# A change to a kernel

A Trainium2 kernel in raw Bass. Each change is traced through the code before it is run; then its result is given, and at the end why.

## The inputs

The reference program's inputs, by name, type and shape:

~~~text
x: float32 [2048, 128]
adj: float32 [2048, 2048]
L0_gnn_W: float32 [128, 128]
L0_gnn_bias: float32 [128]
L0_gnn_b: float32 [1]
L0_ffn_gate_w: float32 [128, 16]
L0_ffn_gate_b: float32 [16]
L0_ffn_w1: float32 [16, 128, 256]
L0_ffn_w2: float32 [16, 128, 256]
L0_ffn_w3: float32 [16, 256, 128]
L1_gnn_W1: float32 [64, 128]
L1_gnn_W2: float32 [64, 64]
L1_gnn_W3: float32 [64, 128]
L1_gnn_U1: float32 [2, 128, 128]
L1_gnn_U2: float32 [2, 128, 128]
L1_gnn_ln_g: float32 [128]
L1_gnn_ln_b: float32 [128]
L1_ffn_Wr: float32 [128, 8]
L1_ffn_br: float32 [8]
L1_ffn_W1: float32 [8, 128, 256]
L1_ffn_b1: float32 [8, 256]
L1_ffn_W2: float32 [8, 256, 128]
L1_ffn_b2: float32 [8, 128]
L1_ffn_gamma: float32 [128]
L1_ffn_beta: float32 [128]
~~~

## The kernel

This version passes the check below. Parts that the changes do not touch are left out, as marked.

~~~python
import math
from contextlib import ExitStack
import concourse.bass as bass
from concourse import mybir
ALU = mybir.AluOpType
ACT = mybir.ActivationFunctionType
F32 = mybir.dt.float32
BF16 = mybir.dt.bfloat16
I32 = mybir.dt.int32
U32 = mybir.dt.uint32
AX_X = mybir.AxisListType.X
P = 128
N = 2048
D = 128
NT = N // P
CH = 512
NC = N // CH
TPC = CH // P
# ... lines 19 to 39 left out
def build(nc, x, adj, L0_gnn_W, L0_gnn_bias, L0_gnn_b, L0_ffn_gate_w, L0_ffn_gate_b, L0_ffn_w1,
# ... lines 41 to 43 left out
    with ExitStack() as ctx:
# ... lines 45 to 49 left out
        big = sb("big", [P, 16384])
        res = sb("res", [P, NT, D])
        xn = sb("xn", [P, NT, D])
        xnT = sb("xnT", [P, N])
# ... lines 54 to 59 left out
        ident = sb("ident", [P, P])
        identb = sb("identb", [P, P], BF16)
        ones = sb("ones", [P, P])
        hacc = sb("hacc", [P, NT, D])
        xa2 = sb("xa2", [P, NT, D])
# ... lines 65 to 67 left out
        bank = ctx.enter_context(nc.psum_tensor("bank", [P, 8, CH], F32))
# ... lines 69 to 87 left out
        def inv_std(ch, ts=slice(0, NT)):
            inv_root(ch, rstd[:, ts], var[:, ts], newt[:, ts])
        def mean_var(ch, ts=slice(0, NT), eps=LN_EPS):
# ... lines 91 to 143 left out
        NB = 4
# ... lines 145 to 595 left out
                def take_xT(m):
                    act.wait_ge(t_done, m + 1)
                    if m >= 2:
                        act.wait_ge(h_done, m - 1)
                    nc.scalar.activation(xsT[:, m % 2, :], bank[:, m % 2, 0:SB], ACT.Copy).then_inc(t_out, 1)
# ... lines 601 to 695 left out
                def turn_x(c):
                    for i in range(TPC):
                        t = c * TPC + i
                        pe.wait_ge(x_done, c * TPC + TPC)
                        mm = nc.tensor.transpose(bank[:, 4 + c % 2, i * P:(i + 1) * P], res[:, t, :], ident[:, :])
                    mm.then_inc(xT_done, 1)
# ... lines 702 to 817 left out
        TOP_P = 0.9
        G = 2
        NG = NT // G
        GW = G * P
        NSEG = (8, 16)
        ROUNDS = (4, 5)
# ... lines 824 to 827 left out
        FIRST = -6.0
# ... lines 829 to 831 left out
        (prob, mk, MT) = carve(2 * G * N, G * N, NT * GW)
        prob = prob.rearrange("p (b s n) -> p b s n", b=2, s=G)
        mk = mk.rearrange("p (s n) -> p s n", s=G)
# ... lines 835 to 838 left out
        ranks = MT[:, 0:N]
        r1s = MT[:, 0:2 * CH].rearrange("p (b n) -> p b n", b=2)
# ... lines 841 to 850 stand in the diff
        cand = sb("cand", [P, 2, G, 64])
        cand1 = cand[:, :, :, :].rearrange("p b s n -> p (b s n)").rearrange("p (s n) -> p s n", s=G)
        top = sb("top", [P, G, 8 * max(ROUNDS)])
        cum = sb("cum", [P, G, 8 * max(ROUNDS)])
        rm8 = sb("rm8", [P, 8])
        negm = sb("negm", [P, 2, G])
        Z = sb("Z", [P, 2, G])
        st = sb("st", [P, 16, G])
        (T_, TB, F_, GE, Q_, FH, V_, SM, LO, HI, THETA, EX, EM, MH, DH) = range(15)
        bt = sb("bt", [P, 13, G])
        (B_R1, B_S1, B_R2, B_S2, B_T2, B_TB, B_TB1, B_TG, B_Y, B_B, B_C, B_U, B_V) = range(13)
        first = sb("first", [P, 1])
# ... lines 863 to 867 left out
        rinv = sb("rinv", [P, NT])
        negb = sb("negb", [P, P], BF16)
        lng = sb("lng", [P, D])
        any4i = sb("any4i", [P, 2 * NG], I32)
        def S(k):
            return st[:, k, :]
        def S1(k, s):
            return st[:, k, s:s + 1]
        def names(prefix, *n):
            return [sem(prefix + "_" + x) for x in n]
        (c_ld, c_ldg, c_wt, c_wt_out, c_xn, c_xT, c_xT_v, c_xT_a, c_kk, c_kk_v, c_kk_a, c_qq, c_qq_v, c_qq_a, c_id,
         c_resb, cch_v) = names(
# ... lines 880 to 899 stand in the diff
# ... lines 900 to 902 left out
        ED, HD = L1_ffn_W1.shape[0], L1_ffn_W1.shape[2]
        HCD = HD // P
# ... lines 905 to 910 left out
        wr, brb = hacc[:, ED + 4, 0:ED], hacc[:, ED + 4, ED:2 * ED]
        r8 = hacc[:, ED + 5, 0:80].rearrange("p (k e) -> p k e", k=10)
        meanb = hacc[:, ED + 6, :]
        hid = prob[:, 0, :, :].rearrange("p s n -> p (s n)").rearrange("p (b u n) -> p b u n", b=2, u=2 * HCD)
# ... lines 915 to 920 left out
        (LG, MX, EX8, RW, LD, M8, SC) = range(7)
# ... lines 922 to 930 stand in the diff
        def chunk_of(ap, c):
            return ap[:, c * CH:(c + 1) * CH]
        def tile_of(ap, t):
            return ap[:, t * P:(t + 1) * P]
        with nc.Block() as block:
# ... lines 936 to 966 left out
            def _(pool):
# ... lines 968 to 981 left out
                def B(k, s):
                    return bt[:, k, s:s + 1]
                def BI(k, s):
                    return bt[:, k, s:s + 1].bitcast(I32)
# ... lines 986 to 992 stand in the diff
                    nc.gpsimd.tensor_scalar(B(B_TG, s), BI(B_TG, s), 1.0 / SLOPE, None, ALU.mult)
# ... lines 994 to 998 left out
                    nc.gpsimd.tensor_scalar(B(B_V, s), B(B_U, s), ONE, ONE - 9.5 * OCTAVE, ALU.min, ALU.max)
                    nc.gpsimd.tensor_scalar(BI(B_T2, s), B(B_U, s), ONE, ONE - 9.5 * OCTAVE, ALU.min, ALU.max
# ... lines 1001 to 1007 stand in the diff
                    nc.gpsimd.tensor_scalar(B(B_C, s), B(B_C, s), -1.0, N + 0.5, ALU.mult, ALU.add)
# ... lines 1009 to 1032 left out
            def _(dve):
# ... lines 1034 to 1036 left out
                def op(ins):
                    ch.mark(ins)
                    return ch.n
# ... lines 1040 to 1045 left out
                def take_xT(n, c):
                    dve.wait_ge(c_xT, n * NC + c + 1)
                    nc.vector.tensor_copy(chunk_of(xnT, c), bank[:, c, :]).then_inc(c_xT_v, 1)
                def take_kk(n, c):
                    dve.wait_ge(c_kk, n * NC + c + 1)
                    nc.vector.tensor_copy(chunk_of(kk, c), bank[:, KB[n][c], :]).then_inc(c_kk_v, 1)
# ... lines 1052 to 1064 left out
                def rest(q):
                    dve.wait_ge(ab_part, 2 * q + 2)
                    nc.vector.tensor_tensor(rows4(r1s[:, q % 2, :]), ab_of(q)[:, :, 1, :], parts[:, 0, q * TPC:(q + 1) * TPC, :],
                                            ALU.subtract
                                            ).then_inc(ab_rest, 1)
                def third(q):
                    dve.wait_ge(ab_mid, q + 1)
                    dve.wait_ge(ab_rest, q + 1)
                    nc.vector.tensor_tensor(flat_parts(2, q), r1s[:, q % 2, :], flat_parts(1, q), ALU.subtract
                                            ).then_inc(ab_fin, 1)
# ... lines 1075 to 1131 left out
                def add_pv(g):
# ... lines 1133 to 1137 left out
                    for s in range(G):
                        nc.vector.scalar_tensor_tensor(
                            out=h[:, g * G + s, :], in0=bank[:, 7, s * P:(s + 1) * P],
# ... lines 1141 to 1147 stand in the diff
                        t = g * G + s
                        nc.vector.scalar_tensor_tensor(out=h[:, t, :], in0=bank[:, 4, s * P:(s + 1) * P],
                                                       scalar=rinv[:, t:t + 1], in1=h[:, t, :], op0=ALU.mult,
                                                       op1=ALU.add).then_inc(rx_added, 1)
# ... lines 1152 to 1161 stand in the diff
                    for s in range(G):
                        op(nc.vector.bn_stats(stats[:, g * G + s, :], h[:, g * G + s, :]))
                def group(n, g):
                    b, gg = g % 2, n * NG + g
# ... lines 1166 to 1178 stand in the diff
                            if s:
# ... lines 1180 to 1185 left out
                                vc = op(nc.vector.max(cg[:, s, 8 * j:8 * j + 8], lowg[:, j * SEG:(j + 1) * SEG]))
# ... lines 1187 to 1198 stand in the diff
                        for s in range(G):
                            since(out_of[s])
                            got[s] = op(nc.vector.max(top[:, s, 8 * r:8 * r + 8], cand2[:, s, :] if n and r else cg[:, s, :]))
                        if r + 1 < ROUNDS[n]:
                            for s in range(G):
                                since(got[s])
# ... lines 1205 to 1210 stand in the diff
                        v = op(nc.vector.tensor_tensor_scan(cum[:, s, 0:R8], ones[:, 0:R8], top[:, s, 0:R8],
# ... lines 1212 to 1216 left out
                    v = op(nc.vector.scalar_tensor_tensor(out=TV, in0=cum[:, :, 0:R8], scalar=4.0, in1=top[:, :, 0:R8],
# ... lines 1218 to 1225 stand in the diff
                        if n and RXG[k] == g:
                            add_rx(k)
                    if n:
# ... lines 1229 to 1243 left out
                        for s in range(G):
# ... lines 1245 to 1247 left out
                            since(f[s])
# ... lines 1249 to 1254 stand in the diff
                    for s in range(G):
# ... lines 1256 to 1261 left out
                    nc.vector.scalar_tensor_tensor(out=fl[:, 0:G], in0=Z[:, b, :], scalar=TOP_P * (1 - SLACK),
                                                   in1=S(SM), op0=ALU.mult, op1=ALU.is_gt).then_inc(flags_up, 1)
                    v = op(nc.vector.tensor_tensor(S(F_), S(SM), S(V_), ALU.subtract))
# ... lines 1265 to 1276 stand in the diff
                            if RXG[k] == g:
                                add_rx(k)
                    dve.wait_ge(flags_sum, gg + 1)
# ... lines 1280 to 1290 left out
                    nc.vector.reciprocal(fsc[:, b, :], S(EM)).then_inc(f_ready, 1)
                row_max(0, 0, 0)
                take_qq(0, 2)
                rest(0)
# ... lines 1295 to 1305 stand in the diff
                dve.wait_ge(c_xT, n * NC + NC)
                nc.vector.tensor_copy(xnT[:, N - CH:N - GW], bank[:, LAST[0], 0:GW]).then_inc(c_xT_v, 1)
                dve.wait_ge(c_kk, n * NC + NC)
                nc.vector.tensor_copy(kk[:, N - CH:N - GW], bank[:, LAST[0], 0:GW]).then_inc(c_kk_v, 1)
# ... lines 1310 to 1315 left out
                    return bank[:, b, :].rearrange("p (t d) -> p t d", t=TPC)
# ... lines 1317 to 1335 stand in the diff
                dve.wait_ge(tq_done, 2 * NG * 4 * G)
# ... lines 1337 to 1361 left out
                dve.wait_ge(d_xT_out, NC + 1)
# ... lines 1363 to 1369 stand in the diff
                dve.wait_ge(d_ex, 1)
# ... lines 1371 to 1377 left out
                nc.vector.tensor_scalar(one[3], r8[:, MX, 0:1], -1.0, None, ALU.mult).then_inc(d_nm, 1)
                dve.wait_ge(d_ex, 2)
                ch.link(nc.vector.reciprocal(one[5], one[4]))
# ... lines 1381 to 1387 stand in the diff
                for k in range(2):
                    nc.vector.tensor_copy(dw1[:, k, :], w1all[:, es[k], :].rearrange("p a h -> p (a h)")
                                          ).then_inc(d_w1, 1)
# ... lines 1391 to 1397 stand in the diff
                for k in range(2):
                    nc.vector.tensor_scalar(dw2s[:, k, :, :].rearrange("p c d -> p (c d)"),
                                            w2all[:, es[k], :].rearrange("p a h -> p (a h)"), one[8 + k], None, ALU.mult
                                            ).then_inc(d_w2, 1)
# ... lines 1402 to 1427 left out
            def _(act):
# ... lines 1429 to 1438 left out
                nc.scalar.activation(wqq[:, :].rearrange("p (r k) -> p r k", r=2),
# ... lines 1440 to 1446 stand in the diff
                def take_qq(n, c):
                    act.wait_ge(c_qq, n * NC + c + 1)
                    nc.scalar.activation(chunk_of(qq, c), bank[:, QB[n][c], :], ACT.Copy).then_inc(c_qq_a, 1)
# ... lines 1450 to 1455 left out
                def exp(n, g, s):
                    b, gg = g % 2, n * NG + g
                    act.wait_ge(nm_ready, gg * G + s + 1)
# ... lines 1459 to 1465 stand in the diff
                    b, gg = g % 2, NG + g
                    act.wait_ge(p_ready, gg * G + s + 1)
                    if k:
                        act.wait_ge(found, 4 * g + (s if g else 2 * s) + 1)
                        t = bt[:, B_T2, s:s + 1]
                    else:
# ... lines 1472 to 1482 stand in the diff
                    act.wait_ge(tq_done, gg * 4 * G + k + 1)
                    if k == 0 and gg:
                        act.wait_ge(pv_done, G * gg)
                    nc.scalar.activation(MT[:, 4 * q:4 * q + 4, s * P:(s + 1) * P],
                                         bank[:, 5 + q % 2, :].rearrange("p (j i) -> p j i", j=4),
                                         ACT.Copy).then_inc(mt_out, 1)
                def take_ab(q):
                    act.wait_ge(ab_done, q + 1)
                    nc.scalar.activation(hacc[:, q * TPC:(q + 1) * TPC, :], ab_of(q)[:, :, 0, :], ACT.Copy
                                         ).then_inc(ab_part, 1)
                    nc.scalar.activation(parts[:, 0, q * TPC:(q + 1) * TPC, :], ab_of(q)[:, :, 1, :], ACT.Copy
                                         ).then_inc(ab_part, 1)
                def second(q):
                    act.wait_ge(ab_rest, q + 1)
                    nc.scalar.activation(parts[:, 1, q * TPC:(q + 1) * TPC, :].rearrange("p t d -> p (t d)"),
# ... lines 1498 to 1509 stand in the diff
                    for s in range(G):
                        nc.scalar.activation(xa2[:, g * G + s, :], bank[:, 7, s * P:(s + 1) * P], ACT.Copy,
                                             scale=fsc[:, g % 2, s:s + 1]).then_inc(xa_out, 1)
# ... lines 1513 to 1515 left out
                second(0)
# ... lines 1517 to 1543 stand in the diff
                nc.scalar.activation(kk[:, N - GW:N], bank[:, LAST[1], 0:GW], ACT.Copy).then_inc(c_kk_a, 1)
                def take_u(p):
                    act.wait_ge(u_done, 2 * p + 2)
                    nc.scalar.activation(xa2[:, p * TPC:(p + 1) * TPC, :],
# ... lines 1548 to 1586 stand in the diff
                                         accum_out=sums4[:, i:i + 1]).then_inc(d_xT_out, 1)
                act.wait_ge(d_nm, 1)
                nc.scalar.activation(r8[:, EX8, :], r8[:, LG, :], ACT.Exp, bias=one[0], accum_out=one[1]
                                     ).then_inc(d_ex, 1)
# ... lines 1591 to 1598 stand in the diff
                        v = c * 2 * HCD + u
                        act.wait_ge(d_h, v + 1)
                        if u == 0 and c >= 2:
                            act.wait_ge(d_y, c - 1)
                        nc.scalar.activation(hid[:, c % 2, u, :], bank[:, v % 4, :], ACT.Gelu,
                                             bias=db1[:, u // HCD, u % HCD:u % HCD + 1]).then_inc(d_hid, 1)
            @block.tensor
            def _(pe):
# ... lines 1607 to 1612 left out
                pe.wait_ge(c_wt_out, 2)
# ... lines 1614 to 1624 stand in the diff
                                     ).then_inc(c_kk, 1)
                def make_qq(n, c):
                    nc.tensor.matmul(bank[:, QB[n][c], :], wqq[:, :], chunk_of(xnT, c), start=True, stop=True
                                     ).then_inc(c_qq, 1)
                def logits(n, g, s, ready=None):
# ... lines 1630 to 1639 left out
                def rx_tile(b, i, t):
                    for jt in range(NT):
                        for k in range(3):
                            mm = nc.tensor.matmul(bank[:, b, i * P:(i + 1) * P], adjT[:, jt, t * P:(t + 1) * P],
                                                  parts[:, k, jt, :], start=(jt == 0 and k == 0),
                                                  stop=(jt == NT - 1 and k == 2))
                    return mm
                def rx_first(u):
# ... lines 1648 to 1664 stand in the diff
                        pe.wait_ge(rx_added, G * g)
                    else:
                        pe.wait_ge(sp_part, 12)
# ... lines 1668 to 1670 left out
                def make_ab(q):
                    if q >= 2:
                        pe.wait_ge(ab_rest, q - 1)
                    b = 4 + 2 * (q % 2)
                    for i in range(TPC):
                        o = (i % 2) * STEPS * D
                        mm = nc.tensor.matmul(bank[:, b + i // 2, o:o + STEPS * D], tile_of(xnT, q * TPC + i),
                                              UT[:, 0:STEPS, :].rearrange("p k d -> p (k d)"), start=True, stop=True)
# ... lines 1679 to 1700 stand in the diff
                def turn_mk(n, g, ks):
                    gg = n * NG + g
# ... lines 1703 to 1713 left out
                def pv(n, g, s):
                    gg = n * NG + g
                    pe.wait_ge(mt_out, gg * 4 * G + 4 * (s + 1))
                    if s == 0:
# ... lines 1718 to 1724 stand in the diff
# ... lines 1725 to 1728 left out
                def flag_sum(gg):
                    pe.wait_ge(flags_up, 2 * (gg + 1))
                    pe.wait_ge(mt_out, gg * 4 * G)
                    if gg == NG:
                        pe.wait_ge(u_act, NC)
                    nc.tensor.matmul(bank[0:1, 5, 0:2 * G], ones[:, 0:1], fl[:, :], start=True, stop=True
                                     ).then_inc(flags_sum, 1)
# ... lines 1736 to 1752 left out
                make_ab(0)
# ... lines 1754 to 1790 stand in the diff
                for i, b in enumerate(LAST):
# ... lines 1792 to 1807 left out
                def u_quad(p):
                    for k in range(2):
# ... lines 1810 to 1819 left out
                        mm.then_inc(u_done, 1)
# ... lines 1821 to 1847 stand in the diff
                    pv(1, g - 1, 0)
# ... lines 1849 to 1854 stand in the diff
                    if g < NG:
                        flag_sum(NG + g)
                for i, (a, e) in enumerate(XS):
                    if i == len(XS) - 1:
                        pe.wait_ge(add_done, NT)
                    for t in range(a, e):
                        pe.wait_ge(d_xn, t + 1)
                        mm = nc.tensor.transpose(bank[:, XB[i], (t - a) * P:(t - a + 1) * P], h[:, t, :], ident[:, :])
                    mm.then_inc(d_xT, 1)
# ... lines 1864 to 1870 stand in the diff
                        if v >= 4:
                            pe.wait_ge(d_hid, v - 3)
# ... lines 1873 to 1903 left out
~~~

## The check

Each version is built for the chip and then run in the instruction-level simulator with its race detector on. The run must end, and the outputs must be finite and agree with the reference within bounds. A version can fail by a data race, a semaphore race, a deadlock, NaN or inf, wrong values, a read of memory that it has not written, or a refusal by the build. The simulator fills memory that was never written with NaN and refuses most reads of bytes that still belong to an earlier tile. The race detector takes semaphore waits and drains, with what follows from them, as order. Queue order serves between TensorE's matmuls and transposes, except in the row-tile case below; on another engine it does not order a compute instruction's write after an earlier compute instruction's read, whatever the distance. It also counts as data races, when nothing orders them, two engines on one PSUM bank and 32-partition quadrant, reads included; two matmuls from different row tiles of one tiling mode into one bank and quadrant; and two Pool instructions in which different Q7 cores both read or both write the same 16 partitions, the cores being counted from each operand's start partition. A wait on an engine's compute instruction covers its earlier compute instructions. Most reads of SBUF or PSUM bytes last written under another tensor's name are refused, padding included.

## Change 1, to the kernel above

~~~diff
--- before.py
+++ after.py
@@ -841,10 +841,11 @@
         MT = MT.rearrange("p (j i) -> p j i", j=NT)
         low = hacc[:, :, :].rearrange("p t d -> p (t d)")
         h = xn
+        w_ = xnT[:, :].rearrange("p (t d) -> p t d", t=NT)
         I8 = mybir.dt.int8
         waste0 = mk[:, 0, :].bitcast(I8).rearrange("p (s k n) -> p s k n", s=G, k=2)
-        waste1 = xnT[:, :].bitcast(I8).rearrange("p (s k n) -> p s k n", s=G, k=2)
         UT = sb("UT", [P, 2 * STEPS, D])
+        waste1 = UT[:, :, :].rearrange("p k d -> p (k d)").bitcast(I8)
         wkk = small
         wqq = sb("wqq", [P, 2 * DA])
         tv = sb("tv", [P, G, 8 * max(ROUNDS)])
@@ -880,20 +881,19 @@
             "c", "ld", "ldg", "wt", "wt_out", "xn", "xT", "xT_v", "xT_a", "kk", "kk_v", "kk_a", "qq", "qq_v", "qq_a",
             "id", "resb", "ch_v")
         (l_done, nm_ready, p_ready, m_ready, f_ready, flags_up, flags_sum, tq_done, mt_out, pv_done, rx_done, rx_added,
-         xa_out, ab_done, ab_rest, ab_part, ab_mid, ab_fin, w_done, sp_done, sp_part, tried, found, u_done, u_act, u_dve,
-         add_done) = names(
+         xa_out, ab_done, ab_rest, ab_part, ab_mid, ab_fin, w_done, sp_done, sp_part, tried, counted, c_ready, found, u_done, u_act,
+         u_dve, add_done) = names(
             "c", "l_done", "nm_ready", "p_ready", "m_ready", "f_ready", "flags_up", "flags_sum", "tq_done", "mt_out",
             "pv_done", "rx_done", "rx_added", "xa_out", "ab_done", "ab_rest", "ab_part", "ab_mid",
             "ab_fin", "w_done", "sp_done", "sp_part",
-            "tried", "found", "u_done", "u_act", "u_dve", "add_done")
+            "tried", "counted", "c_ready", "found", "u_done", "u_act", "u_dve", "add_done")
         KB = ((4, 5, 6, 7), (0, 1, 2, 3))
         QB = ((0, 4, 5, 6), (0, 4, 5, 6))
         LAST = (3, 7)
         UB = (7, 5, 6)
-        WB = ((6, 4), (4, 7))
-        WT = [(0, 1, 2)] + [(2 + g,) for g in range(1, NG)] + [(10, 11), (12, 13), (14, 15)]
-        WU = [4] * NG + [4, 7, 4]
-        RXG = (2, 2, 3, 3, 4, 4, 5, 5)
+        WB = (4, 6)
+        WU = [4, 4, 7, 4, 7, 4, 4, 4]
+        RXG = (4, 4, 5, 5, 6, 6, 7, 7)
         PV_FIRST = [k + 1 < RXG[k] + k % 2 for k in range(NG)]
         def ab_of(q):
             b = 4 + 2 * (q % 2)
@@ -922,9 +922,9 @@
         idx8 = sb("idx8", [P, 8], U32)
         sums4 = r8[:, 8, 2:2 + NC + 1]
         one = [r8[:, 7 + k // 8, k % 8:k % 8 + 1] for k in range(24)]
-        (d_ld, d_ldw, d_xn, d_xT, d_xT_out, d_meanb, d_lg, d_nm, d_ex, d_top, d_e21, d_w1, d_w2, d_h, d_hid, d_y,
-         d_out, d_store) = names("d", "ld", "ldw", "xn", "xT", "xT_out", "meanb", "lg", "nm", "ex", "top",
-                                 "e21", "w1", "w2", "h", "hid", "y", "out", "store")
+        (d_ld, d_ldw, d_xn, d_xT, d_xT_out, d_meanb, d_nm, d_ex, d_w1, d_w2, d_h, d_hid, d_y,
+         d_out, d_store) = names("d", "ld", "ldw", "xn", "xT", "xT_out", "meanb", "nm", "ex",
+                                 "w1", "w2", "h", "hid", "y", "out", "store")
         FIRST_TILES = (NG - 1) * G
         XS = [(0, 4), (4, 8), (8, 12), (12, FIRST_TILES), (FIRST_TILES, NT)]
         XB = (0, 1, 2, 3, 4)
@@ -986,7 +986,11 @@
                 def after_first(g, s):
                     b = g % 2
                     pool.wait_ge(tried, 4 * g + (s if g else 2 * s) + 1)
-                    nc.gpsimd.tensor_scalar(B(B_Y, s), B(B_S1, s), float(N), 0.5 * 2.0 ** FIRST, ALU.add, ALU.mult)
+                    if g:
+                        nc.gpsimd.tensor_scalar(B(B_Y, s), B(B_S1, s), float(N), 0.5 * 2.0 ** FIRST, ALU.add, ALU.mult)
+                    else:
+                        pool.wait_ge(counted, 2 * s + 1)
+                        nc.gpsimd.tensor_scalar(B(B_Y, s), B(B_S1, s), 2.0 ** FIRST, None, ALU.mult)
                     nc.gpsimd.tensor_scalar(B(B_TG, s), Z[:, b, s:s + 1], 1.0 - TOP_P, None, ALU.mult)
                     pool.drain()
                     nc.gpsimd.tensor_tensor(B(B_B, s), B(B_Y, s), B(B_R1, s), ALU.subtract)
@@ -1001,7 +1005,11 @@
                                             ).then_inc(found, 1)
                 def after_second(g, s):
                     pool.wait_ge(tried, 4 * g + (s + 3 if g else 2 * s + 2))
-                    nc.gpsimd.tensor_scalar(B(B_C, s), B(B_S2, s), float(N), 0.5, ALU.add, ALU.mult)
+                    if g:
+                        nc.gpsimd.tensor_scalar(B(B_C, s), B(B_S2, s), float(N), 0.5, ALU.add, ALU.mult)
+                    else:
+                        pool.wait_ge(counted, 2 * s + 2)
+                        nc.gpsimd.tensor_scalar(B(B_C, s), B(B_S2, s), 1.0, None, ALU.mult)
                     nc.gpsimd.tensor_tensor(B(B_TG, s), B(B_TG, s), B(B_V, s), ALU.add)
                     pool.drain()
                     nc.gpsimd.tensor_tensor(B(B_Y, s), B(B_C, s), B(B_T2, s), ALU.mult)
@@ -1141,7 +1149,7 @@
                             scalar=fsc[:, g % 2, s:s + 1], in1=h[:, g * G + s, :], op0=ALU.mult, op1=ALU.add
                             ).then_inc(add_done, 1)
                 def add_rx(g):
-                    dve.wait_ge(rx_done, len(WT) + g + 1)
+                    dve.wait_ge(rx_done, NG + g + 1)
                     if PV_FIRST[g]:
                         dve.wait_ge(add_done, G * (g + 1))
                     for s in range(G):
@@ -1152,10 +1160,22 @@
                 def take_w(u):
                     dve.wait_ge(rx_done, u + 1)
                     dve.wait_ge(ab_part, 2 * NC)
-                    for i, t in enumerate(WT[u]):
-                        nc.vector.scalar_tensor_tensor(out=hacc[:, t, :], in0=bank[:, WU[u], i * P:(i + 1) * P],
-                                                       scalar=rinv[:, t:t + 1], in1=hacc[:, t, :],
-                                                       op0=ALU.mult, op1=ALU.add).then_inc(w_done, 1)
+                    if u == 1:
+                        dve.wait_ge(u_done, 2 * NC)
+                        dve.wait_ge(w_done, G)
+                        nc.vector.tensor_copy(w_[:, 0:G, :], hacc[:, 0:G, :]).then_inc(w_done, 1)
+                    for s in range(G):
+                        t = G * u + s
+                        nc.vector.scalar_tensor_tensor(out=(w_ if u else hacc)[:, t, :],
+                                                       in0=bank[:, WU[u], s * P:(s + 1) * P], scalar=rinv[:, t:t + 1],
+                                                       in1=hacc[:, t, :], op0=ALU.mult, op1=ALU.add).then_inc(w_done, 1)
+                def count(s, k):
+                    dve.wait_ge(p_ready, NG * G + s + 1)
+                    if k:
+                        dve.wait_ge(found, 2 * s + 1)
+                    nc.vector.tensor_scalar(mk[:, 1, :], prob[:, 0, s, :], bt[:, B_T2, s:s + 1] if k else first[:, 0:1],
+                                            None, ALU.is_lt, ALU.add, accum_out=bt[:, 2 * k + B_S1, s:s + 1]
+                                            ).then_inc(counted, 1)
                 def stats_of(g):
                     dve.wait_ge(add_done, G * (g + 1))
                     dve.wait_ge(rx_added, G * (g + 1))
@@ -1166,13 +1186,16 @@
                     R8 = 8 * ROUNDS[n]
                     SEG = N // NSEG[n]
                     cg = cand1 if n else cand[:, b, :, :]
-                    dve.wait_ge(p_ready, gg * G + G)
+                    if n:
+                        dve.wait_ge(p_ready, gg * G + G)
+                    else:
+                        dve.wait_ge(c_ready, gg * G + G)
                     lowg = low
                     if n and g == 0:
                         lowg = mk[:, 1, :]
-                        dve.wait_ge(tq_done, gg * 4 * G)
+                        dve.wait_ge(counted, 3)
                     if n and g == 1:
-                        dve.wait_ge(sp_done, 12)
+                        dve.wait_ge(w_done, NT - G + 1)
                     if n:
                         for s in range(G):
                             dve.wait_ge(found, 4 * g + (s + 3 if g else 2 * s + 2))
@@ -1187,12 +1210,12 @@
                             if s == 0 and g + 1 < NG:
                                 row_max(n, g + 1, 1)
                             if g == 0:
-                                take_w(NG + 1 + s)
+                                if s == 0:
+                                    count(1, 1)
+                                take_w(1 + s)
                         op(nc.vector.scalar_tensor_tensor(out=S(FH), in0=Z[:, b, :], scalar=1.0 - TOP_P, in1=S(Q_),
                                                           op0=ALU.mult, op1=ALU.subtract))
-                    else:
-                        op(nc.vector.tensor_scalar(S(FH), Z[:, b, :], -TOP_P, None, ALU.mult))
-                    fh = ch.n
+                        fh = ch.n
                     out_of = [ch.n] * G
                     got = [0] * G
                     for r in range(ROUNDS[n]):
@@ -1205,6 +1228,9 @@
                                 left = cand2[:, s, :] if n else cg[:, s, :]
                                 out_of[s] = op(nc.vector.match_replace(left, top[:, s, 8 * r:8 * r + 8],
                                                                        left if r else cg[:, s, :], -1.0))
+                    if n == 0:
+                        dve.wait_ge(p_ready, gg * G + G)
+                        fh = op(nc.vector.tensor_scalar(S(FH), Z[:, b, :], -TOP_P, None, ALU.mult))
                     since(fh)
                     for s in range(G):
                         since(got[s])
@@ -1218,8 +1244,15 @@
                                                           op0=ALU.mult, op1=ALU.add))
                     since(v)
                     vV = op(nc.vector.tensor_reduce(S(V_), TV, AX_X, ALU.min))
+                    if n == 0 and g == 0:
+                        third(1)
+                        for q in range(2, NC):
+                            rest(q)
+                            third(q)
                     if n == 0 and g + 1 < NG:
-                        row_max(n, g + 1, 1)
+                        row_max(n, g + 1, 0)
+                    if n and g < 2:
+                        take_w(6 if g else 3)
                     since(vV)
                     dve.wait_ge(tq_done, gg * 4 * G)
                     for k in range(0, NG, 2):
@@ -1249,6 +1282,8 @@
                             e[s] = op(nc.vector.match_replace(mk[:, s, N // 2 - 1::-1], eq8[:, 0, s, :],
                                                               prob[:, b, s, N // 2 - 1::-1], 0.0))
                         src = mk
+                        if g == 0:
+                            take_w(4)
                     else:
                         src = prob[:, b, :, :]
                         e = [0] * G
@@ -1265,12 +1300,17 @@
                     since(v)
                     nc.vector.scalar_tensor_tensor(out=fl[:, G:2 * G], in0=Z[:, b, :], scalar=TOP_P * (1 + SLACK),
                                                    in1=S(F_), op0=ALU.mult, op1=ALU.is_le).then_inc(flags_up, 1)
-                    if g + 2 < NG:
+                    if n == 0 and g + 1 < NG:
+                        row_max(n, g + 1, 1)
+                    if n and g + 2 < NG:
                         row_max(n, g + 2, 0)
-                    if n == 0:
-                        if g == 0:
-                            dve.wait_ge(c_id, NT + 1)
-                        take_w(g)
+                    if n == 0 and g == 0:
+                        dve.wait_ge(c_id, NT + 1)
+                        take_w(0)
+                    if n and g == 0:
+                        take_w(5)
+                    if n and g == 1:
+                        take_w(7)
                     if n and g:
                         add_pv(g - 1)
                         for k in range(1, NG, 2):
@@ -1295,11 +1335,6 @@
                 row_max(0, 0, 1)
                 third(0)
                 rest(1)
-                row_max(0, 1, 0)
-                third(1)
-                for q in range(2, NC):
-                    rest(q)
-                    third(q)
                 for g in range(NG):
                     group(0, g)
                 n = 1
@@ -1317,19 +1352,22 @@
                 def xa_quad(p):
                     dve.wait_ge(u_done, 2 * p + 1)
                     nc.vector.tensor_tensor(quad(h, p), quad(h, p), psum_quad(UB[2 * p % 3]), ALU.add).then_inc(u_dve, 1)
+                dve.wait_ge(tq_done, NG * 4 * G)
+                count(0, 0)
+                row_max(n, 0, 1)
                 for p in range(2):
                     xa_quad(p)
-                row_max(n, 0, 1)
+                count(0, 1)
+                count(1, 0)
+                row_max(n, 1, 0)
                 for p in range(2, NC):
                     xa_quad(p)
-                row_max(n, 1, 0)
-                take_w(NG)
                 dve.wait_ge(u_dve, NC)
                 for g in range(NG):
                     group(n, g)
-                    if g >= 2:
-                        stats_of(g - 2)
-                stats_of(NG - 2)
+                    for k in range(NG - 1):
+                        if RXG[k] == g:
+                            stats_of(k)
                 ch.sync()
                 dve.wait_ge(c_ldg, 32)
                 dve.wait_ge(c_resb, NT)
@@ -1363,7 +1401,7 @@
                 ch.link(nc.vector.tensor_reduce(one[15], sums4, AX_X, ALU.add))
                 nc.vector.tensor_scalar(meanb, ones[:, :], one[15], 1.0 / N, ALU.mult, ALU.mult).then_inc(d_meanb, 1)
                 dve.wait_ge(d_ld, 96)
-                dve.wait_ge(d_lg, 1)
+                dve.wait_ge(d_xT, len(XS) + 1)
                 ch.link(nc.vector.tensor_tensor(r8[:, LG, :], bank[:, 0, 8:8 + ED], brb, ALU.add))
                 ch.link(nc.vector.max(r8[:, MX, :], r8[:, LG, :]))
                 nc.vector.tensor_scalar(one[0], r8[:, MX, 0:1], -1.0, None, ALU.mult).then_inc(d_nm, 1)
@@ -1381,7 +1419,7 @@
                 ch.link(nc.vector.tensor_scalar(r8[:, EX8, :], r8[:, EX8, :], one[5], None, ALU.mult))
                 ch.link(nc.vector.max(r8[:, M8, :], r8[:, EX8, :]))
                 v = op(nc.vector.max_index(idx8[:, :], r8[:, M8, :], r8[:, EX8, :]))
-                nc.vector.tensor_tensor(one[6], r8[:, M8, 1:2], r8[:, M8, 0:1], ALU.subtract).then_inc(d_top, 1)
+                nc.vector.tensor_tensor(one[6], r8[:, M8, 1:2], r8[:, M8, 0:1], ALU.subtract).then_inc(d_nm, 1)
                 since(v)
                 dve.wait_ge(d_ldw, 32)
                 es = [bass.ds(dve.value_load(idx8[0:1, k:k + 1], min_val=0, max_val=ED - 1), 1) for k in range(2)]
@@ -1391,7 +1429,7 @@
                 for k in range(2):
                     nc.vector.tensor_copy(db1[:, k, :], b1all[:, es[k], :].rearrange("p a h -> p (a h)")
                                           ).then_inc(d_w1, 1)
-                dve.wait_ge(d_e21, 1)
+                dve.wait_ge(d_ex, 3)
                 ch.link(nc.vector.tensor_scalar(one[8], one[7], 1.0, None, ALU.add))
                 ch.link(nc.vector.reciprocal(one[8], one[8]))
                 ch.link(nc.vector.tensor_tensor(one[9], one[7], one[8], ALU.mult))
@@ -1440,7 +1478,7 @@
                                      bcast(bank[:, 6, 0:DA].unsqueeze(1), [P, 2, DA]), ACT.Copy).then_inc(c_wt_out, 1)
                 def take_xT(n, c):
                     act.wait_ge(c_xT, n * NC + c + 1)
-                    nc.scalar.activation(chunk_of(xnT, c), bank[:, c, :], ACT.Copy).then_inc(c_xT_a, 1)
+                    nc.scalar.activation(chunk_of(xnT, c), bank[:, 4 if n else c, :], ACT.Copy).then_inc(c_xT_a, 1)
                 def take_kk(n, c):
                     act.wait_ge(c_kk, n * NC + c + 1)
                     nc.scalar.activation(chunk_of(kk, c), bank[:, KB[n][c], :], ACT.Copy).then_inc(c_kk_a, 1)
@@ -1459,7 +1497,8 @@
                     if gg >= 2:
                         act.wait_ge(f_ready, gg - 1)
                     if n == 0:
-                        nc.scalar.activation(cand[:, b, s, :], cand[:, b, s, :], ACT.Exp, bias=negm[:, b, s:s + 1])
+                        nc.scalar.activation(cand[:, b, s, :], cand[:, b, s, :], ACT.Exp, bias=negm[:, b, s:s + 1]
+                                             ).then_inc(c_ready, 1)
                     nc.scalar.activation(prob[:, b, s, :], bank[:, 0:4, :].rearrange("p b n -> p (b n)"), ACT.Exp,
                                          bias=negm[:, b, s:s + 1], accum_out=Z[:, b, s:s + 1]).then_inc(p_ready, 1)
                 def below(g, s, k):
@@ -1472,11 +1511,14 @@
                         if g:
                             act.wait_ge(found, 4 * (g - 1) + (s + 3 if g > 1 else 2 * s + 2))
                         t = first[:, 0:1]
-                    waste = waste1 if g else waste0
-                    nc.scalar.activation(waste[:, s, 0, :], prob[:, b, s, :], ACT.Relu, bias=t, scale=-1.0,
-                                         accum_out=bt[:, 2 * k + B_R1, s:s + 1])
-                    nc.scalar.activation(waste[:, s, 1, :], prob[:, b, s, :], ACT.Sign, bias=t, scale=-1.0,
-                                         accum_out=bt[:, 2 * k + B_S1, s:s + 1]).then_inc(tried, 1)
+                    waste = waste1 if g else waste0[:, s, 0, :]
+                    ins = nc.scalar.activation(waste, prob[:, b, s, :], ACT.Relu, bias=t, scale=-1.0,
+                                               accum_out=bt[:, 2 * k + B_R1, s:s + 1])
+                    if g:
+                        nc.scalar.activation(waste, prob[:, b, s, :], ACT.Sign, bias=t, scale=-1.0,
+                                             accum_out=bt[:, 2 * k + B_S1, s:s + 1]).then_inc(tried, 1)
+                    else:
+                        ins.then_inc(tried, 1)
                 def copy_MT(n, g, k):
                     gg = n * NG + g
                     s, q = divmod(k, 4)
@@ -1498,12 +1540,12 @@
                                          r1s[:, q % 2, :], ACT.Copy).then_inc(ab_mid, 1)
                 def take_part(half, j):
                     if half == 0 and j == 0:
-                        act.wait_ge(rx_done, len(WT))
+                        act.wait_ge(rx_done, NG)
                     for i in range(2):
                         q = 2 * half + i
                         act.wait_ge(sp_done, 6 * half + 2 * j + i + 1)
                         nc.scalar.activation(parts[:, j, q * TPC:(q + 1) * TPC, :].rearrange("p t d -> p (t d)"),
-                                             bank[:, WB[half][i], :], ACT.Copy).then_inc(sp_part, 1)
+                                             bank[:, WB[i], :], ACT.Copy).then_inc(sp_part, 1)
                 def take_pv(g):
                     act.wait_ge(pv_done, G * (g + 1))
                     act.wait_ge(f_ready, g + 1)
@@ -1517,27 +1559,26 @@
                 exp(0, 0, 1)
                 take_ab(2)
                 second(1)
+                take_ab(3)
+                second(2)
+                second(3)
                 for g in range(NG + 1):
-                    if g + 1 < NG:
-                        exp(0, g + 1, 0)
-                    if g == NG:
-                        for c in range(3):
-                            take_xT(1, c)
+                    if g >= 2:
+                        take_pv(g - 2)
                     if g:
                         for k in range(4 * G):
                             copy_MT(0, g - 1, k)
-                            if g == NG and k in (1, 3, 5):
+                            if g == NG - 1 and k in (1, 3):
                                 take_kk(1, k // 2)
-                    if g == NG:
+                    if g < NG and g % 2 and g > 1:
+                        take_xT(1, g // 2 - 1)
+                    if g == NG - 1:
+                        take_kk(1, 2)
                         take_qq(1, 0)
-                    if g == 0:
-                        take_ab(3)
-                        second(2)
-                        second(3)
                     if g + 1 < NG:
+                        exp(0, g + 1, 0)
                         exp(0, g + 1, 1)
-                    if g:
-                        take_pv(g - 1)
+                take_pv(NG - 1)
                 act.wait_ge(c_xT, NC + NC + 1)
                 nc.scalar.activation(xnT[:, N - GW:N], bank[:, LAST[1], 0:GW], ACT.Copy).then_inc(c_xT_a, 1)
                 act.wait_ge(c_kk, NC + NC + 1)
@@ -1548,39 +1589,34 @@
                                          bank[:, UB[(2 * p + 1) % 3], :].rearrange("p (t d) -> p t d", t=TPC), ACT.Copy
                                          ).then_inc(u_act, 1)
                 exp(1, 0, 0)
-                for p in range(2):
-                    take_u(p)
                 act.wait_ge(c_id, NT + 1)
                 below(0, 0, 0)
                 exp(1, 0, 1)
-                for p in range(2, NC):
+                for p in range(2):
                     take_u(p)
                 below(0, 0, 1)
                 below(0, 1, 0)
                 exp(1, 1, 0)
+                for p in range(2, NC):
+                    take_u(p)
                 below(0, 1, 1)
-                below(1, 0, 0)
-                exp(1, 1, 1)
-                take_part(0, 0)
-                below(1, 1, 0)
-                take_part(0, 1)
-                take_part(0, 2)
-                below(1, 0, 1)
-                take_part(1, 0)
-                below(1, 1, 1)
-                take_part(1, 1)
-                take_part(1, 2)
-                for g in range(1, NG + 1):
-                    if g + 1 < NG:
+                for g in range(NG + 1):
+                    if g and g + 1 < NG:
                         exp(1, g + 1, 0)
-                    for k in range(4 * G):
-                        copy_MT(1, g - 1, k)
+                    if g:
+                        for k in range(4 * G):
+                            copy_MT(1, g - 1, k)
                     if g + 1 < NG:
                         below(g + 1, 0, 0)
                         exp(1, g + 1, 1)
                         below(g + 1, 1, 0)
                         below(g + 1, 0, 1)
+                        if g in (2, 3):
+                            take_part(g - 2, 0)
                         below(g + 1, 1, 1)
+                        if g in (2, 3):
+                            take_part(g - 2, 1)
+                            take_part(g - 2, 2)
                 for i, (a, e) in enumerate(XS):
                     act.wait_ge(d_xT, i + 1)
                     nc.scalar.activation(xnT[:, a * P:e * P], bank[:, XB[i], 0:(e - a) * P], ACT.Copy,
@@ -1591,8 +1627,8 @@
                 act.wait_ge(d_nm, 2)
                 nc.scalar.activation(r8[:, EX8, :], r8[:, RW, :], ACT.Exp, bias=one[3], accum_out=one[4]
                                      ).then_inc(d_ex, 1)
-                act.wait_ge(d_top, 1)
-                nc.scalar.activation(one[7], one[6], ACT.Exp).then_inc(d_e21, 1)
+                act.wait_ge(d_nm, 3)
+                nc.scalar.activation(one[7], one[6], ACT.Exp).then_inc(d_ex, 1)
                 act.wait_ge(d_w1, 4)
                 for c in range(NC):
                     for u in range(2 * HCD):
@@ -1614,11 +1650,17 @@
                 nc.tensor.matmul(bank[:, 6, 0:DA], raw1[0:DA, :], raw2[0:DA, DA:2 * DA], start=True, stop=True
                                  ).then_inc(c_wt, 1)
                 def turn_x(n, c):
+                    if n:
+                        pe.wait_ge(xa_out, (c + 1) * TPC)
+                        pe.wait_ge(w_done, G)
+                        if c:
+                            pe.wait_ge(c_xT_a, 2 + c)
                     for i in range(TPC):
                         t = c * TPC + i
                         if n == 0:
                             pe.wait_ge(c_xn, t + 1)
-                        mm = nc.tensor.transpose(bank[:, c, i * P:(i + 1) * P], (xa2 if n else h)[:, t, :], ident[:, :])
+                        mm = nc.tensor.transpose(bank[:, 4 if n else c, i * P:(i + 1) * P], (xa2 if n else h)[:, t, :],
+                                                 ident[:, :])
                     mm.then_inc(c_xT, 1)
                 def make_kk(n, c):
                     nc.tensor.matmul(bank[:, KB[n][c], :], wkk[:, :], chunk_of(xnT, c), start=True, stop=True
@@ -1648,17 +1690,14 @@
                     if u == 0:
                         pe.wait_ge(c_id, NT + 1)
                         pe.wait_ge(ab_fin, NC)
-                    elif u < NG:
-                        pe.wait_ge(w_done, WT[u][0])
-                    elif u == NG:
-                        pe.wait_ge(w_done, WT[u][0])
+                    elif u == 1:
                         pe.wait_ge(c_qq_v, 2 + 1)
-                    elif u == NG + 1:
+                    elif u == 2:
                         pe.wait_ge(u_dve, NC)
                     else:
-                        pe.wait_ge(w_done, WT[u - 1][0])
-                    for i, t in enumerate(WT[u]):
-                        mm = rx_tile(WU[u], i, t)
+                        pe.wait_ge(w_done, G * (u - 1 if u < 6 else u) + 1)
+                    for s in range(G):
+                        mm = rx_tile(WU[u], s, G * u + s)
                     mm.then_inc(rx_done, 1)
                 def rx(g):
                     if g:
@@ -1679,22 +1718,16 @@
                     mm.then_inc(ab_done, 1)
                 def less_w(half, j):
                     if j == 0:
-                        pe.wait_ge(w_done, NT)
-                        pe.wait_ge(u_act, NC)
-                        pe.wait_ge(u_dve, NC)
-                        if half:
-                            pe.wait_ge(sp_part, 6)
-                        else:
-                            pe.wait_ge(c_id, NT + 1)
+                        pe.wait_ge(w_done, NT + 1)
+                        pe.wait_ge(mt_out, (NG + 2 + half) * 4 * G)
                     for i in range(2):
                         q = 2 * half + i
                         if j:
                             pe.wait_ge(sp_part, 6 * half + 2 * (j - 1) + i + 1)
-                        mm = nc.tensor.matmul(bank[:, WB[half][i], :], ident[:, :],
-                                              hacc[:, q * TPC:(q + 1) * TPC, :].rearrange("p t d -> p (t d)"), start=True,
-                                              stop=(j == 0))
+                        mm = nc.tensor.matmul(bank[:, WB[i], :], ident[:, :],
+                                              xnT[:, q * CH:(q + 1) * CH], start=True, stop=(j == 0))
                         for k in range(j):
-                            mm = nc.tensor.matmul(bank[:, WB[half][i], :], negb[:, :],
+                            mm = nc.tensor.matmul(bank[:, WB[i], :], negb[:, :],
                                                   parts[:, k, q * TPC:(q + 1) * TPC, :].rearrange("p t d -> p (t d)"),
                                                   start=False, stop=(k == j - 1))
                         mm.then_inc(sp_done, 1)
@@ -1718,7 +1751,7 @@
                         if n == 0 and g:
                             pe.wait_ge(xa_out, G * g)
                         if n and g == 0:
-                            pe.wait_ge(sp_part, 12)
+                            pe.wait_ge(w_done, G * 5 + 1)
                         if n and g:
                             pe.wait_ge(add_done, G * g)
                     src = xa2 if n else h
@@ -1754,37 +1787,35 @@
                 make_ab(1)
                 logits(0, 0, 1)
                 make_ab(2)
+                make_ab(3)
                 logits(0, 1, 0)
-                make_ab(3)
-                for g in range(NG):
-                    if g:
-                        turn_mk(0, g - 1, range(2))
-                        rx_first(g)
+                rx_first(0)
+                logits(0, 1, 1)
+                flag_sum(0)
+                for g in range(1, NG):
+                    turn_mk(0, g - 1, range(2))
+                    if g + 1 < NG:
+                        logits(0, g + 1, 0)
+                    else:
+                        pe.wait_ge(p_ready, NG * G)
+                        make_kk(1, 0)
+                    turn_mk(0, g - 1, range(2, 4))
+                    if g == NG - 1:
+                        make_kk(1, 1)
+                    turn_mk(0, g - 1, range(4, 8))
+                    if g % 2 and g > 1:
+                        turn_x(1, g // 2 - 1)
+                    pv(0, g - 1, 0)
                     if g + 1 < NG:
                         logits(0, g + 1, 1)
-                    if g == 0:
-                        rx_first(0)
-                    if g:
-                        turn_mk(0, g - 1, range(2, 8))
-                    if g == NG - 1:
-                        pe.wait_ge(p_ready, NG * G)
-                        for c in range(3):
-                            pe.wait_ge(xa_out, (c + 1) * TPC)
-                            turn_x(1, c)
-                    if g:
-                        pv(0, g - 1, 0)
-                    if g + 2 < NG:
-                        logits(0, g + 2, 0)
+                    else:
+                        pe.wait_ge(c_xT_a, 2 + 3)
+                        make_kk(1, 2)
+                        pe.wait_ge(c_kk_a, 2 + 1)
+                        make_qq(1, 0)
                     flag_sum(g)
-                    if g:
-                        pv(0, g - 1, 1)
-                turn_mk(0, NG - 1, range(2))
-                for c in range(3):
-                    pe.wait_ge(c_xT_a, 2 + c + 1)
-                    make_kk(1, c)
-                    turn_mk(0, NG - 1, range(2 * c + 2, 2 * c + 4))
-                pe.wait_ge(c_kk_a, 2 + 1)
-                make_qq(1, 0)
+                    pv(0, g - 1, 1)
+                turn_mk(0, NG - 1, range(8))
                 for s in range(G):
                     pv(0, NG - 1, s)
                 pe.wait_ge(xa_out, NT)
@@ -1821,27 +1852,29 @@
                 logits(1, 0, 0, ready1)
                 for c in range(2, NC):
                     make_qq(1, c)
+                logits(1, 0, 1)
                 for p in range(2):
                     u_quad(p)
-                logits(1, 0, 1)
+                logits(1, 1, 0)
                 for p in range(2, NC):
                     u_quad(p)
-                logits(1, 1, 0)
-                rx_first(NG)
-                rx_first(NG + 1)
+                rx_first(1)
                 logits(1, 1, 1)
-                rx_first(NG + 2)
-                for j in range(3):
-                    less_w(0, j)
+                rx_first(2)
+                rx_first(3)
+                rx_first(4)
                 logits(1, 2, 0)
-                for j in range(3):
-                    less_w(1, j)
+                rx_first(5)
                 flag_sum(NG)
                 for g in range(1, NG + 1):
+                    if g in (3, 4):
+                        pe.wait_ge(sp_part, 6 * (g - 2))
                     turn_mk(1, g - 1, range(2))
                     if g + 1 < NG:
                         logits(1, g + 1, 1)
                     turn_mk(1, g - 1, range(2, 8))
+                    if g == 1:
+                        rx_first(6)
                     for k in range(0, NG, 2):
                         if RXG[k] == g:
                             rx(k)
@@ -1849,6 +1882,11 @@
                     if g + 2 < NG:
                         logits(1, g + 2, 0)
                     pv(1, g - 1, 1)
+                    if g == 1:
+                        rx_first(7)
+                    if g in (2, 3):
+                        for j in range(3):
+                            less_w(g - 2, j)
                     for k in range(1, NG, 2):
                         if RXG[k] == g:
                             rx(k)
@@ -1864,7 +1902,7 @@
                 pe.wait_ge(d_xT_out, NC + 1)
                 pe.wait_ge(d_ld, 96)
                 pe.wait_ge(d_meanb, 1)
-                nc.tensor.matmul(bank[:, 0, 8:8 + ED], meanb, wr, start=True, stop=True).then_inc(d_lg, 1)
+                nc.tensor.matmul(bank[:, 0, 8:8 + ED], meanb, wr, start=True, stop=True).then_inc(d_xT, 1)
                 def up(c):
                     for u in range(2 * HCD):
                         v = c * 2 * HCD + u
~~~

### Trace

1. Hunks in order.
   - Views: `w_` is xnT as tiles. `waste1` moves from xnT to UT bytes, one [P, N] int8 row.
   - Names: `counted` and `c_ready` are added. `d_lg`, `d_top` and `d_e21` fold into `d_xT`, `d_nm` and `d_ex`. `WT` is dropped; `WB`, `WU` and `RXG` change.
   - Pool: for g == 0 the counts come from DVE (bt B_S1, B_S2), with waits on `counted`.
   - DVE `add_rx`, `take_w`, `count`: `rx_done` offset NG; w tiles go to `w_`; `count` writes mk[:, 1, :].
   - DVE `group`: start waits (`c_ready`, `counted`, `w_done`), `count(1, 1)`, moved `take_w`, `row_max`, `third` and `rest`, FH moved.
   - DVE main: `row_max` and `count` reordered, `stats_of` by RXG; tail waits renamed.
   - ACT: `take_xT` from bank 4, `c_ready` increment, `below` without Sign for g == 0, `take_part` banks, new loop order.
   - PE: `turn_x` to bank 4, `rx_first` waits, `less_w` from xnT, `pv` wait, new order.

2. Is `waste1` big enough? `make_ab` puts two runs of `STEPS * D` columns in one 512-column bank, which suggests STEPS = 2. UT is then 4 * 128 fp32 = 2048 bytes, matching N int8 elements. UT's last visible PE readers belong to `make_ab` and, presumably, `u_quad`. ACT reaches `below(1, ...)` only after `take_u(3)`, which waits `u_done` 8. That line closes the hazard against PE.

3. Does `waste1` collide with itself? Relu and Sign now write the same bytes back to back on ACT, and nobody reads them. That is a write after a write on one engine. The Trainium skill calls ScalarE's queue strict FIFO; the check names only a write after a read as unordered by a queue. This stays a lesser doubt, as does `count(0, 1)` followed by `count(1, 0)` on mk[:, 1, :].

4. Is the count arithmetic equal? The Sign sum S gives (S + N) / 2; for g == 0 the is_lt sum is already the count, and Pool multiplies it by `2.0 ** FIRST` or 1.0. `2 * k + B_S1` gives rows 1 and 3, which are B_S1 and B_S2. The values agree.

5. Do the `counted` waits meet their producers? Issue order is count(0,0) = 1, (0,1) = 2, (1,0) = 3, (1,1) = 4. Pool asks 1 and 3 in `after_first`, 2 and 4 in `after_second`. `count(0, 1)` needs `found` 1, which needs `counted` 1 and `tried` 1. `group(1, 0)` at s = 1 needs `found` 4, hence `counted` 4. `count(1, 1)` is issued at s == 0, after that trip's `max`, and needs only `found` 3. The order is satisfiable. Whether `row_max` orders the preceding `max` reads of mk[:, 1, :] before this write depends on lines left out.

6. Does the first layer progress? `rx_first(0)` waits `ab_fin` 4. The last `third` is now inside `group(0, 0)`, before `row_max(0, 1, 0)` and its flags. PE issues `make_ab(3)` and `logits(0, 1, 0)` before `rx_first(0)`. ACT issues `take_ab(3)`, `second(2)`, `second(3)` without needing group 0's flags. `group(0, 0)` starts on `c_ready` 2, from exp(0,0,0) and exp(0,0,1), both earlier in ACT. No cycle appears there.

7. Now `w_done`, with G = 2, NT = 16, NG = 8. Increments:
   - `take_w(0)` in `group(0, 0)`: two, total 2.
   - `take_w(1)`: the `tensor_copy(w_[:, 0:G, :], ...)` adds one, the two tiles two, total 5.
   - `take_w(2)`: 7. Both come from `take_w(1 + s)` in `group(1, 0)`.
   - `take_w(3)` (after vV): 9. `take_w(4)` (after match_replace): 11. `take_w(5)` (end of the group): 13.
   - `take_w(6)` in `group(1, 1)` after vV: 15. `take_w(7)` near its end: 17.

   PE agrees: u = 3 asks `G * 2 + 1` = 5, after `take_w(1)` frees bank 4; u = 4 asks 7 for bank 7; u = 5 asks 9; u = 6 asks `G * 6 + 1` = 13; u = 7 asks 15; `less_w` asks `NT + 1` = 17. The totals are therefore right.

8. What does `group(1, 1)` ask at its head? `if n and g == 1: dve.wait_ge(w_done, NT - G + 1)` is 16 - 2 + 1 = 15. When DVE arrives there, its own queue has issued `take_w(0)` to `take_w(5)`, so `w_done` is 13. The missing two come from `take_w(6 if g else 3)` with g = 1, which stands after `vV = op(nc.vector.tensor_reduce(...))` in the same call, below the wait. DVE's queue is in order, so `take_w(6)` cannot issue while that wait blocks.

9. Can anything else raise `w_done`? All printed increments are in `take_w`, which is a DVE helper. Its calls are `take_w(1 + s)`, `take_w(6 if g else 3)`, `take_w(4)`, `take_w(0)`, `take_w(5)`, `take_w(7)`. The old `take_w(NG)` before the group loop is removed, and the per-group `take_w(g)` for n == 0 now runs only for g == 0. So tiles 12 and 13 are added nowhere before that wait. In the old version the point was guarded by `sp_done, 12`, fed by PE and ACT rather than by DVE's own later work. DVE waits for itself on every schedule.

10. Would the hazard it guards be real? From g = 1, `lowg` is `low`, all of hacc, while `take_w(6)` and `take_w(7)` still read `hacc[:, 12..15, :]` as `in1` later in that group. The guard and its placement conflict in any case, but the block is met before any overwriting.

11. Remaining places, briefly. `less_w(0)` waits `w_done` 17 and `mt_out`, and is never reached. The tail renames count properly: `d_nm` 1, 2, 3 and `d_ex` 1, 2, 3 come one each in order; `d_xT` is `len(XS)` transposes plus one matmul. `RXG` pairs (4,4) to (7,7) give `rx_done` NG + k + 1.

12. Weighing. The write-after-write places in step 3 are possible race reports. The wait for 15 with 13 available, whose remainder lies behind it on the same queue, is certain on every schedule. PE, ACT and Pool then stall behind DVE. The forecast is that the run never ends: a deadlock at the head of `group(1, 1)`.

Verdict before the run: it deadlocks (chance of passing: 4 in 100).

### Result

The version failed with a data race.

~~~text
RaceCondition: Single-core race (core 0)
WRITE(big) without proper synchronization with prior op WRITE(big) which is DVE instruction #1087, but this WRITE is only synchronized with DVE instructions through #1084.
Prior Instruction I-6887 : DVE TensorScalarPtr wait:S[c_found]>=1 out=[dt.float32@big_set+10240:[[16384, 128], [1, 2048]], dt.float32@bt_set+6:[[26, 128], [1, 1]]] in=[dt.float32@big_set:[[16384, 128], [1, 2048]], dt.float32@bt_set+8:[[26, 128], [1, 1]]] op0=AluOpType.is_lt reverse0=False op1=AluOpType.add reverse1=False apply_transpose=False is_tensor_scalar_addr=False is_scalar_tensor_tensor=False is_tensor_tensor_scan=False negate_second_output=False  update:S[c_counted]++1
Current Instruction I-6889 : DVE TensorScalarPtr wait:S[c_p_ready]>=18 out=[dt.float32@big_set+10240:[[16384, 128], [1, 2048]], dt.float32@bt_set+3:[[26, 128], [1, 1]]] in=[dt.float32@big_set+2048:[[16384, 128], [1, 2048]], dt.float32@first_set:[[1, 128], [1, 1]]] op0=AluOpType.is_lt reverse0=False op1=AluOpType.add reverse1=False apply_transpose=False is_tensor_scalar_addr=False is_scalar_tensor_tensor=False is_tensor_tensor_scan=False negate_second_output=False  update:S[c_counted]++1
~~~

## Trying a fix

The message names two DVE writes of `mk[:, 1, :]` in `big`. Prior I-6887, `count(0, 1)`, is DVE #1087; current I-6889, `count(1, 0)`, is ordered only through #1084. Change 1 made `mk[:, 1, :]` the output of every `count`, and `count(1, 0)` waits only for ACT's `p_ready` 18. A wait for `counted` 2 supplies the order. The same slip stands where `count(1, 1)` overwrites what `max` just read (wait for `vc`) and where Relu and Sign share `waste1` on ACT (drains). Behind it, steps 8 to 10 hold: `group(1, 1)` waits for `w_done` 15 at 13, while `low` covers tiles still unread. Using `mk[:, 1, :]` there after `tq_done` 72, and `low` from group 2 after `w_done` 17, cures both.

~~~diff
--- before.py
+++ after.py
@@ -1174,4 +1174,6 @@
                     if k:
                         dve.wait_ge(found, 2 * s + 1)
+                    elif s:
+                        dve.wait_ge(counted, 2 * s)
                     nc.vector.tensor_scalar(mk[:, 1, :], prob[:, 0, s, :], bt[:, B_T2, s:s + 1] if k else first[:, 0:1],
                                             None, ALU.is_lt, ALU.add, accum_out=bt[:, 2 * k + B_S1, s:s + 1]
@@ -1192,9 +1194,12 @@
                         dve.wait_ge(c_ready, gg * G + G)
                     lowg = low
-                    if n and g == 0:
+                    if n and g < 2:
                         lowg = mk[:, 1, :]
-                        dve.wait_ge(counted, 3)
-                    if n and g == 1:
-                        dve.wait_ge(w_done, NT - G + 1)
+                        if g:
+                            dve.wait_ge(tq_done, gg * 4 * G)
+                        else:
+                            dve.wait_ge(counted, 3)
+                    if n and g == 2:
+                        dve.wait_ge(w_done, NT + 1)
                     if n:
                         for s in range(G):
@@ -1212,4 +1217,5 @@
                             if g == 0:
                                 if s == 0:
+                                    since(vc)
                                     count(1, 1)
                                 take_w(1 + s)
@@ -1513,7 +1519,10 @@
                         t = first[:, 0:1]
                     waste = waste1 if g else waste0[:, s, 0, :]
+                    if g:
+                        act.drain()
                     ins = nc.scalar.activation(waste, prob[:, b, s, :], ACT.Relu, bias=t, scale=-1.0,
                                                accum_out=bt[:, 2 * k + B_R1, s:s + 1])
                     if g:
+                        act.drain()
                         nc.scalar.activation(waste, prob[:, b, s, :], ACT.Sign, bias=t, scale=-1.0,
                                              accum_out=bt[:, 2 * k + B_S1, s:s + 1]).then_inc(tried, 1)
~~~

The wait for `counted` 2 orders the two reported writes, and the other waits and drains order each later reuse of scratch. In `group(1, 1)`, `tq_done` 72 needs PE work fed only by `group(1, 0)`, and `w_done` 17 is complete when `group(1, 2)` begins. The risk lies in left-out lines of `group` that may expect `low` in group 1, and in races of the much reordered second layer that no run has reached. Passing is somewhat more likely than not. Chance of passing: 57 in 100.

The patched version passed the check.

The run confirms the whole patch in the simulator; it was not run on a chip. The patch cures the reported race and the self-wait. No run tested the `vc` wait or ACT drains alone. Whether the `max` reads were unordered against `count(1, 1)` before the `vc` wait turns on lines left out, so the try's "same slip" is not shown for that place. The `tq_done` wait gives up overlap of group 1's scratch writes with `turn_mk(1, 0)`. The forecast's "fed only by `group(1, 0)`" is too narrow: that PE work also needs ACT's `exp` and `copy_MT`.

## Why change 1 failed

The deciding rule is the check's: semaphore waits and drains make order, and DVE queue order does not serve for two writes. The kernel before the change had no `count`; ACT's `below` wrote a separate plane for each `s` and for each of Relu and Sign, and where the two trials `k` shared a plane the second waited on `found`.

Likely only the checker objects to the reported pair: the overlapped bytes are waste, the sums go to different bt columns, and the Trainium skill's PSUM page calls VectorE's queue strict FIFO. No chip run shows it.

The second fault's rule is that an engine cannot wait for an increment that stands behind the wait on its own in-order queue. Before the change this place waited for `sp_done` 12, raised by PE.

The trace in hindsight. Step 3 named the very pair, then shelved it as a "lesser doubt" because the check's sentence on queue order names a write after a read. That sentence grants queue order only to TensorE, and the sentence before it names waits and drains as order; neither gives queue order to two DVE writes. Step 4's "The values agree" holds only without ties: with a Sign of 0 at equality, an element equal to the threshold adds a half to (S + N) / 2 and nothing under `is_lt`. Step 5 tested whether `counted` waits could be met, not whether each `count` waited for the one before. Step 12 then ranked the race as merely possible, below the deadlock, though `count(1, 0)` is issued before `group(1, 0)` and no timing supplies the missing order.

The deadlock of steps 7 to 9 recounts correctly, but no run reported it, since the race stopped the version first. The patched version lacks that wait: group 1 takes `mk[:, 1, :]`, and the wait for `w_done` 17 stands in group 2, behind `take_w(7)`. The Relu and Sign doubt of step 3 is met there by drains.

To carry over. When a change sends several non-TensorE instructions' throwaway outputs to one scratch buffer, check that each has a semaphore path or a drain from the previous writer; under this check, queue order and unread data do not excuse the overlap.
